# A change to a kernel

A Trainium2 kernel in raw Bass. Each change is traced through the code before it is run; then its result is given, and at the end why.

## The inputs

From the reference program:

~~~python
kernel_name = 'mk_lm_tower_d1_tok_ids512_r4_312ec1'
~~~

The reference program's inputs, by name, type and shape:

~~~text
x: int32 [128, 128]
L0_tok_pos_table: float32 [512, 128]
L0_tok_nest_table: float32 [16, 128]
L0_tok_seg_table: float32 [8, 128]
L0_tok_W: float32 [384, 128]
L0_attn_wq: float32 [128, 8, 64]
L0_attn_bq: float32 [8, 64]
L0_attn_wk: float32 [128, 8, 64]
L0_attn_bk: float32 [8, 64]
L0_attn_wv: float32 [128, 8, 64]
L0_attn_bv: float32 [8, 64]
L0_attn_wo: float32 [8, 64, 128]
L0_attn_bo: float32 [128]
L0_ffn_router_w: float32 [8, 128]
L0_ffn_router_b: float32 [8]
L0_ffn_fc1_w: float32 [8, 512, 128]
L0_ffn_fc1_b: float32 [8, 512]
L0_ffn_fc2_w: float32 [8, 128, 256]
L0_ffn_fc2_b: float32 [8, 128]
~~~

## The kernel

This version passes the check below. Parts that the changes do not touch are left out, as marked.

~~~python
import numpy as np
import concourse.bass as bass
from concourse import mybir
from concourse.alu_op_type import AluOpType as ALU
from contextlib import ExitStack
S = 128
D = 128
HEADS, HD = 8, 64
PAIRS = HEADS // 2
NEST, SEG = 16, 8
PARTS = 3
CODES = PARTS * (NEST + SEG)
EXPERTS, HID = 8, 256
FC1 = 2 * HID
GB = 4
OB = 2 * GB
BLK = 256
ROW = D + 3
TOPK = 2
LISTS = TOPK * EXPERTS
XBUFS = 8
WBUFS = 4
NEG_INF = -10000000000.0
HUGE = 3.0e38
EPS = 1e-5
LEAD = 64
SW_LEAD = 16
def octet_steps(previous):
    steps = []
    def late(*step):
        if step[1] >= 0 or previous:
            steps.append(step)
    for k in range(OB):
        half, n = k // GB, k % GB
        g = half - 1
        steps.append(("scores", k))
        steps.append(("query", half + 1, n))
        late("scale1", k - 1)
        steps.append(("max", k))
        steps.append(("value", half + 1, n))
        steps.append(("key", half + 1, n))
        late("probsT", k - 1)
        steps.append(("exp", k, 0))
        late("project", k - 2)
        late("mix", k - 1)
        if n == 0:
            late("route_choose", g - 1)
            late("route_ranks", g - 1)
        elif n == 1:
            late("route_rows", g - 1)
            late("route_norm", g)
        elif n == 2:
            late("route_scale", g)
            late("route_normT", g)
        elif n == 3:
            late("route_logits", g)
        steps.append(("scale0", k))
        if n == 0:
            steps.append(("onehot", half + 2))
        elif n == 1:
            steps.append(("embed", half + 2))
            late("route_weight", g - 1)
            late("scatter", g - 1, 0, 2)
        elif n == 2:
            steps.append(("norm", half + 2))
            late("scatter", g - 1, 2, 5)
        elif n == 3:
            steps.append(("normT", half + 2))
            steps.append(("residual", half + 1))
            late("scatter", g - 1, 5, TOPK * GB)
        steps.append(("exp", k, 1))
    return steps
def last_steps():
    return [(st[0], st[1] + (OB if st[0] in ("project", "probsT", "mix", "scale1") else 2), *st[2:])
            for st in octet_steps(True) if st[1] < 0]
def first_steps():
    return ([(w, g) for g in range(2) for w in ("onehot", "embed", "norm", "normT")] + [("residual", 0)] +
            [(w, 0, n) for n in range(PAIRS) for w in ("query", "value", "key")])
def build(nc, a, out, codes_dram, xs, pads, spare, nseq):
    F32, F32R, BF16, I32 = mybir.dt.float32, mybir.dt.float32r, mybir.dt.bfloat16, mybir.dt.int32
    ACT = mybir.ActivationFunctionType
    AX = mybir.AxisListType.X
    groups = nseq // GB
    octets = nseq // OB
    U32 = mybir.dt.uint32
    NT = nseq * S
    PH = NT // BLK + EXPERTS
    R = NT + BLK
    PR = EXPERTS * (R + BLK)
    BLOCKS = TOPK * PR // BLK
    TRASH = LISTS + EXPERTS
    ctx = ExitStack()
    with ctx:
        def sb(name, shape, dt=F32):
            return ctx.enter_context(nc.sbuf_tensor(name, shape, dt))
        def sem(name):
            return ctx.enter_context(nc.semaphore(name))
        led = []
        def led_sem(name):
            s = sem(name)
            led.append(s)
            return s
# ... lines 103 to 120 left out
        onehot = sb("onehot", [CODES, GB * S], BF16)
        h = [sb(f"h{i}", [S, GB, D]) for i in range(2)]
        stats = sb("stats", [S, GB, 6]); moments = sb("moments", [S, GB, 2])
# ... lines 124 to 131 left out
        def scratch(room, parts, cols, dt=F32):
            at = taken[room]
            n = cols // 2 if dt == BF16 else cols
            taken[room] += n
            t = v[room][0:parts].rearrange("p a b -> p (a b)")[:, at:at + n]
            return t if dt == F32 else t.bitcast(dt)
# ... lines 138 to 140 left out
        codes_sb = scratch(0, nseq, 2 * S, BF16).rearrange("p (a s) -> p a s", a=2)
# ... lines 142 to 149 left out
        probsT = sb("probsT", [S, HEADS, S])
        mixedT = sb("mixedT", [128, PAIRS, S])
        h2 = [sb(f"h2_{i}", [S, GB, D]) for i in range(2)]
        residual = [sb(f"residual{i}", [S, GB, D]) for i in range(2)]
        earlier = sb("earlier", [128, 128], BF16)
        ones = sb("ones", [128, 128], BF16)
        expert_no = sb("expert_no", [S, EXPERTS])
        region = sb("region", [S, TOPK, EXPERTS])
        w_router = sb("w_router", [D, EXPERTS]); bias_r = sb("bias_r", [S, EXPERTS])
# ... lines 159 to 161 left out
        x2T = sb("x2T", [D, GB * S])
        logits = sb("logits", [S, GB, EXPERTS]); top = sb("top", [S, GB, EXPERTS]); top_at = sb("top_at", [S, GB, EXPERTS], U32)
        top_no = sb("top_no", [S, GB, TOPK]); chosen = sb("chosen", [S, TOPK, GB, EXPERTS], BF16)
        gap = sb("gap", [S, GB]); gap_exp = sb("gap_exp", [S, GB]); gap_one = sb("gap_one", [S, GB])
        ranks = sb("ranks", [S, 2, TOPK, GB, EXPERTS]); filled = sb("filled", [S, GB + 1, TOPK, EXPERTS])
# ... lines 167 to 189 left out
        ps = ctx.enter_context(nc.psum_tensor("ps", [128, 8, 512], F32))
        SCORES, PROBST, MIX, QUERY, KEY, VALUE = 0, 2, 4, 5, 6, 7
        s_const = sem("s_const"); s_x = sem("s_x"); s_w = sem("s_w"); s_wqkv = sem("s_wqkv"); s_codes = sem("s_codes")
        s_codes_out = sem("s_codes_out"); s_pads = sem("s_pads"); s_pads_out = sem("s_pads_out"); s_pool = sem("s_pool"); s_dve = sem("s_dve"); s_table_ps = sem("s_table_ps")
# ... lines 194 to 213 left out
        logits_ready = led_sem("logits_ready"); top_ready = led_sem("top_ready"); top_at_ready = led_sem("top_at_ready")
# ... lines 215 to 218 left out
        filled_step = led_sem("filled_step"); rows_a = led_sem("rows_a"); rows_b = led_sem("rows_b"); rows_c = led_sem("rows_c")
# ... lines 220 to 234 left out
        def carry_wait(eng):
            eng.sem_inc(wait_carried, 1)
        XB, H1, H2, YB = [0, 7], [1, 3], [2, 4], [5, 6]
        @block.sync
        def _(sp):
# ... lines 240 to 255 left out
            sp.dma_start(w2[:], a["w2"]).then_inc(s_w1, 16)
            sp.dma_start(w_router[:], a["wr"]).then_inc(s_w1, 16)
            sp.dma_start(bias_r[:], a["br"].broadcast_to([S, EXPERTS])).then_inc(s_w1, 16)
            sp.dma_start(b2_raw[:], a["b2"].broadcast_to([2, EXPERTS * D])).then_inc(s_w1, 16)
            sp.wait_ge(s_codes, 2)
            cd = codes_dram.rearrange("k (b s) -> b k s", s=S)
            sp.dma_start(cd[0:nseq], codes_sb[:]).then_inc(s_codes_out, 16)
            sp.dma_start(cd[nseq:nseq + OB], codes_sb[0:OB]).then_inc(s_codes_out, 16)
            sp.wait_ge(s_codes_out, 32)
            def load_codes(G, par):
                sp.wait_ge(onehot_ready, LEAD + G - 1)
                sp.dma_start(code_rows[par][0:PARTS * NEST], codes_dram[0:1, bass.ds(G * GB * S, GB * S)].broadcast_to([PARTS * NEST, GB * S])).then_inc(codes_in[par], 16)
                sp.dma_start(code_rows[par][PARTS * NEST:CODES], codes_dram[1:2, bass.ds(G * GB * S, GB * S)].broadcast_to([PARTS * SEG, GB * S])).then_inc(codes_in[par], 16)
            def octet(o, steps):
                for st in steps:
                    if st == ("scores", 0):
                        load_codes(2 * o + 2, 0)
                    if st == ("scores", 4):
                        load_codes(2 * o + 3, 1)
                    if st[0] == "route_norm":
                        G = 2 * o + st[1]
                        sp.wait_ge(h2_ready, LEAD + GB * (G + 1))
                        sp.dma_start(hview[G], h2[st[1] % 2][:]).then_inc(h2_stored[st[1] % 2], 16)
            def pad():
                sp.wait_ge(ends_ready, LEAD + 1)
                sp.wait_ge(s_trash, 16 * 4)
                carry_wait(sp)
                for n in range(LISTS):
                    end = sp.value_load(ends[0:1, n:n + 1], min_val=0, max_val=TOPK * PR - BLK)
                    sp.dma_start(xs[bass.ds(end, BLK)], pads[n]).then_inc(padded, 16)
                sp.wait_ge(padded, LEAD + 16 * LISTS)
                for par in range(2):
                    sp.wait_ge(scattered[par], SW_LEAD + 16 * TOPK * GB * octets)
                sp.wait_ge(table_ready, LEAD + 1)
                sp.wait_ge(s_w1lo, 2)
            def load_block(i, j):
                n = XBUFS * i + j
                sp.wait_ge(added[j], SW_LEAD + 32 * i)
                carry_wait(sp)
                sp.wait_ge(h2_full, LEAD + n - WBUFS + 1)
                carry_wait(sp)
                entry = sp.value_load(table[0:1, bass.ds(n, 1)], min_val=0, max_val=16 * (BLOCKS - 1) + EXPERTS - 1)
                first = nc.s_assert_within((entry >> 4) * BLK, 0, (BLOCKS - 1) * BLK)
                e = nc.s_assert_within(entry & 15, 0, EXPERTS - 1)
                sp.dma_start(xt[j], xs[bass.ds(first, BLK)].rearrange("(p r) c -> p r c", r=2)).then_inc(xt_in[j], 16)
                sp.dma_start(b1_now[j][:], a["b1"][bass.ds(e * 128, 128)]).then_inc(xt_in[j], 16)
                sp.dma_start(w1_now[j % WBUFS][:].bitcast(F32), w1_parts[:, bass.ds(e, 1)].bitcast(F32).rearrange("p a b c -> p (a b) c")).then_inc(w1_in[j % WBUFS], 16)
            load_codes(0, 0)
            load_codes(1, 1)
            for n in range(3):
# ... lines 306 to 309 left out
                else:
                    for k in range(TOPK):
                        idle = xs[k * PR + EXPERTS * R:(k + 1) * PR].rearrange("(n p r) c -> p n (r c)", n=EXPERTS, r=2)
                        sp.dma_start(idle, rows).then_inc(s_trash, 16)
                sp.wait_ge(s_trash, 16 * (n + 1) if n < TOPK else 16 * 4)
                if n < TOPK:
                    sp.sem_inc(s_pads_out, 1)
            octet(0, octet_steps(False))
            with sp.Fori(1, octets) as o:
                octet(o, octet_steps(True))
            octet(octets - 1, last_steps())
            pad()
            with sp.Fori(0, TOPK * PH // XBUFS) as i:
# ... lines 323 to 329 left out
        def _(pool):
            own = [0]
            def link(ins):
                own[0] += 1
                ins.then_inc(p_own, 1)
                pool.wait_ge(p_own, own[0])
# ... lines 336 to 358 left out
            pool.iota(small[:, 0:1], pattern=[[0, 1]], base=0, channel_multiplier=1,
                      allow_small_or_imprecise_dtypes=True).then_inc(s_const, 1)
            def step(o, st):
                kind, i = st[0], st[1]
                if kind == "embed":
                    G = 2 * o + i
                    pool.wait_ge(moments_ready, LEAD + G + 1)
                    pool.wait_ge(normed_ready, LEAD + G)
                    carry_wait(pool)
                    pool.tensor_scalar(var_eps[:], moments[:, :, 1], EPS, None, ALU.add).then_inc(var_ready, 1)
                    pool.wait_ge(var_ready, LEAD + G + 1)
                    pool.tensor_tensor(rstd[:], var_eps[:], minus_half[:], ALU.pow).then_inc(rstd_ready, 1)
                elif kind == "route_norm":
                    G = 2 * o + i
                    pool.wait_ge(moments2_ready, LEAD + G + 1)
                    pool.wait_ge(normed2_ready, LEAD + G)
                    carry_wait(pool)
                    pool.tensor_scalar(var_eps2[:], moments2[:, :, 1], EPS, None, ALU.add).then_inc(var2_ready, 1)
                    pool.wait_ge(var2_ready, LEAD + G + 1)
                    pool.tensor_tensor(rstd2[:], var_eps2[:], minus_half[:], ALU.pow).then_inc(rstd2_ready, 1)
                    pool.wait_ge(scattered[i % 2], SW_LEAD + 16 * TOPK * GB * (o + (i - i % 2) // 2))
                    pool.wait_ge(token_ready, LEAD + G)
                    carry_wait(pool)
                    pool.tensor_scalar(normed2[i % 2][:, :, D + 2:ROW].bitcast(I32), normed2[1 - i % 2][:, :, D + 2:ROW].bitcast(I32),
                                       float(GB * S), None, ALU.add).then_inc(token_ready, 1)
                elif kind == "scale0":
                    b, par = OB * o + i, i % 2
                    pool.wait_ge(inv0_ready, LEAD + b + 1)
                    carry_wait(pool)
                    pool.tensor_tensor(probs[par][:, 0:4], probs[par][:, 0:4], inv_sums[par][:, 0:4].unsqueeze(2).broadcast_to([S, 4, S]),
                                       ALU.mult).then_inc(scaled0, 1)
                elif kind == "residual":
                    G = 2 * o + i
                    pool.wait_ge(embedded, LEAD + G + 1)
                    pool.wait_ge(h2_ready, LEAD + GB * (G - 1))
                    pool.tensor_tensor(residual[i % 2][:], h[i % 2][:], bias_o[:].unsqueeze(1).broadcast_to([S, GB, D]),
                                       ALU.add).then_inc(residual_ready, 1)
                elif kind == "route_ranks":
                    G = 2 * o + i
                    pool.wait_ge(ranks_ready, LEAD + G + 1)
                    for j in range(GB):
                        pool.tensor_tensor(filled[:, j + 1], filled[:, j], ranks[:, 1, :, j], ALU.add).then_inc(filled_step, 1)
                        pool.wait_ge(filled_step, LEAD + GB * G + j + 1)
                    pool.tensor_tensor(rows_f[:], ranks[:, 0], filled[:, 0:GB].rearrange("p j k e -> p k j e"), ALU.add).then_inc(rows_c, 1)
                    pool.wait_ge(rows_c, LEAD + G + 1)
                    pool.wait_ge(rows_b, LEAD + G)
                    carry_wait(pool)
                    pool.tensor_tensor(rows_2[:], rows_f[:], chosen[:], ALU.mult).then_inc(rows_a, 1)
                    pool.tensor_copy(filled[:, 0], filled[:, GB]).then_inc(filled_next, 1)
                elif kind == "scatter":
                    G, par = 2 * o + i, i % 2
                    pool.wait_ge(row_ready, LEAD + G + 1)
                    pool.wait_ge(weight1_ready, LEAD + G + 1)
                    pool.wait_ge(token_ready, LEAD + G + 1)
                    pool.wait_ge(normed2_ready, LEAD + G + 1)
                    carry_wait(pool)
                    for k, j in [divmod(n, GB) for n in range(st[2], st[3])]:
                        pool.indirect_dma_start(xs, bass.IndirectOffsetOnAxis(ap=row[par][:, k, j:j + 1].bitcast(U32), axis=0),
                                                normed2[par][:, j], None).then_inc(scattered[par], 16)
# ... lines 418 to 428 left out
            pool.wait_ge(filled_start, LEAD + 1)
            for st in first_steps():
                step(0, st)
            for st in octet_steps(False):
                step(0, st)
            with pool.Fori(1, octets) as o:
                for st in octet_steps(True):
                    step(o, st)
            steps = last_steps()
            n = steps.index(("route_ranks", 1)) + 1
            for st in steps[:n]:
                step(octets - 1, st)
            pool.wait_ge(filled_next, LEAD + 2 * octets)
            pool.tensor_copy(ends[:], filled[0:1, 0].rearrange("p k e -> p (k e)")).then_inc(ends_ready, 1)
            for st in steps[n:]:
# ... lines 444 to 457 left out
        def _(act):
# ... lines 459 to 462 left out
            def halve(n, z):
                act.wait_ge(x3T_full, LEAD + n + 1)
                act.wait_ge(h2_full, LEAD + n - 1)
                nc.scalar.copy(x3_hi[z], ps[:, XB[z], 0:BLK]).then_inc(x3hi_ready, 1)
            def block_of(n, j, last=False):
                z = j % 2
                act.wait_ge(h1_full, LEAD + n + 1)
                act.wait_ge(actT_ready, LEAD + 2 * (n - 1))
                for f in range(2):
                    nc.scalar.activation(gate[z][:, f], ps[:, H1[z], f * BLK:(f + 1) * BLK], ACT.Silu,
                                         bias=b1_now[j][:, f:f + 1]).then_inc(gate_ready, 1)
                    if f == 0 and not last:
                        halve(n + 1, 1 - z)
            def step(o, st):
                kind, i = st[0], st[1]
                if kind == "normT":
                    G, par = 2 * o + i, i % 2
                    act.wait_ge(normT_full, LEAD + G + 1)
                    act.wait_ge(v_full, LEAD + GB * (G - 1))
                    act.wait_ge(qk_full, LEAD + 2 * PAIRS * (G - 1))
                    nc.scalar.copy(xT_hi[par][:], ps[:, VALUE]).then_inc(xhi_ready, 1)
                elif kind in ("query", "key"):
                    G, par, pair = 2 * o + i, i % 2, st[2]
                    n = 2 * pair + (kind == "key")
                    act.wait_ge(qk_full, LEAD + 2 * PAIRS * G + n + 1)
                    if n == 0:
                        act.wait_ge(scores_full, LEAD + GB * (G - 1))
                    if kind == "query":
                        nc.scalar.activation(qT[par][:, pair], ps[:, QUERY], ACT.Identity, bias=bias_q8[:, pair:pair + 1],
                                             scale=HD ** -0.5).then_inc(qk_ready, 1)
                    else:
                        nc.scalar.activation(kT[par][:, pair], ps[:, KEY], ACT.Identity, bias=bias_qk[:, 1, pair:pair + 1],
                                             scale=1.0).then_inc(qk_ready, 1)
                elif kind == "value":
                    G, par, j = 2 * o + i, i % 2, st[2]
                    act.wait_ge(v_full, LEAD + GB * G + j + 1)
                    act.wait_ge(mix_full, LEAD + GB * (G - 2) + j + 1)
                    nc.scalar.copy(v[par][:, j], ps[:, VALUE]).then_inc(v_ready, 1)
                elif kind == "route_normT":
                    G = 2 * o + i
                    act.wait_ge(x2T_full, LEAD + G + 1)
                    act.wait_ge(logits_full, LEAD + G)
                    nc.scalar.copy(x2T[:], ps[:, KEY]).then_inc(x2T_ready, 1)
                elif kind == "exp":
                    b, par, half = OB * o + i, i % 2, st[2]
                    if half == 0:
                        act.wait_ge(max_ready, LEAD + b + 1)
                        act.wait_ge(pTb_full, LEAD + b - 1)
                    for n in range(half * PAIRS, (half + 1) * PAIRS):
                        ins = nc.scalar.activation(probs[par][:, n], masked[par][:, n], ACT.Exp, bias=neg_max[par][:, n:n + 1],
                                                   scale=1.0, accum_out=sums[par][:, n:n + 1])
                    ins.then_inc(probs_ready if half else exp0_ready, 1)
                elif kind == "probsT":
                    b = OB * o + i
                    act.wait_ge(pTa_full, LEAD + b + 1)
                    act.wait_ge(mix_full, LEAD + b)
                    nc.scalar.copy(probsT[:, 0:4], ps[:, PROBST]).then_inc(pTa_ready, 1)
                elif kind == "route_ranks":
                    G = 2 * o + i
                    act.wait_ge(gap_ready, LEAD + G + 1)
                    act.wait_ge(weight1_ready, LEAD + G)
                    nc.scalar.activation(gap_exp[:], gap[:], ACT.Exp).then_inc(gap_exp_ready, 1)
                elif kind == "mix":
                    b = OB * o + i
                    act.wait_ge(mix_full, LEAD + b + 1)
                    act.wait_ge(project_full, LEAD + b)
                    nc.scalar.copy(mixedT[:], ps[:, MIX]).then_inc(mixT_ready, 1)
            for st in first_steps():
                step(0, st)
            act.wait_ge(s_w1, 16 * 6)
            act.wait_ge(s_ones, 1)
            nc.scalar.copy(ones_r[:], ones_f[:]).then_inc(s_bhi, 1)
            nc.scalar.copy(b2_hi[:], b2_raw[:]).then_inc(s_bhi, 1)
            for n in range(2):
                nc.scalar.copy(w1_parts[:, n * EXPERTS // 2:(n + 1) * EXPERTS // 2, 0], w1_raw[n][:]).then_inc(s_w1hi, 1)
            act.wait_ge(s_w1lo, 2)
            for st in octet_steps(False):
                step(0, st)
            with act.Fori(1, octets) as o:
                for st in octet_steps(True):
                    step(o, st)
            for st in last_steps():
                step(octets - 1, st)
            nc.scalar.activation(table_in[:], zeros[:, 0:1], ACT.Silu).then_inc(silu_in, 1)
            act.wait_ge(silu_in, LEAD + 1)
            halve(0, 0)
            with act.Fori(0, TOPK * PH // XBUFS - 1) as i:
# ... lines 550 to 554 left out
        def _(dve):
            own = [0]
            def link(ins):
                own[0] += 1
                ins.then_inc(s_dve, 1)
                dve.wait_ge(s_dve, own[0])
            V = nc.vector
# ... lines 562 to 612 left out
            def step(o, st):
                kind, i = st[0], st[1]
                G, b, par = 2 * o + i, OB * o + i, i % 2
                if kind == "onehot":
                    dve.wait_ge(codes_in[par], LEAD + 16 * (G - par + 2))
                    dve.wait_ge(embed_full, LEAD + G)
                    V.tensor_scalar(onehot[:], code_rows[par][:], part_code[:], None, ALU.is_equal).then_inc(onehot_ready, 1)
                elif kind == "embed":
                    dve.wait_ge(embed_full, LEAD + G + 1)
                    dve.wait_ge(residual_ready, LEAD + G - 1)
                    V.tensor_tensor(h[par][:], ps[:, VALUE].rearrange("p (j d) -> p j d", j=GB),
                                    pos_emb[:].unsqueeze(1).broadcast_to([S, GB, D]), ALU.add).then_inc(embedded, 1)
                    dve.wait_ge(embedded, LEAD + G + 1)
                    dve.wait_ge(normed_ready, LEAD + G)
                    for j in range(GB):
                        ins = V.bn_stats(stats[:, j], h[par][:, j])
                    ins.then_inc(bn_done, 1)
                    dve.wait_ge(bn_done, LEAD + G + 1)
                    carry_wait(dve)
                    for j in range(GB):
                        ins = V.bn_aggr(moments[:, j], stats[:, j])
# ... lines 634 to 638 left out
                        ins = V.tensor_scalar(normed[:, j], h[par][:, j], moments[:, j, 0:1], rstd[:, j:j + 1],
                                              ALU.subtract, ALU.mult)
                    ins.then_inc(normed_ready, 1)
                elif kind == "normT":
                    dve.wait_ge(xhi_ready, LEAD + G + 1)
                    V.tensor_tensor(xT_lo[par][:], ps[:, VALUE], xT_hi[par][:].bitcast(F32), ALU.subtract).then_inc(xlo_ready, 1)
                elif kind == "scores":
                    dve.wait_ge(scores_full, LEAD + b + 1)
# ... lines 647 to 695 left out
                elif kind == "route_logits":
                    dve.wait_ge(logits_full, LEAD + G + 1)
                    dve.wait_ge(top_at_ready, LEAD + G)
                    V.tensor_tensor(logits[:], ps[:, KEY, 0:GB * EXPERTS].rearrange("p (j e) -> p j e", j=GB),
                                    bias_r[:].unsqueeze(1).broadcast_to([S, GB, EXPERTS]), ALU.add).then_inc(logits_ready, 1)
                    dve.wait_ge(logits_ready, LEAD + G + 1)
                    dve.wait_ge(gap_ready, LEAD + G)
                    carry_wait(dve)
                    for j in range(GB):
                        ins = V.max(top[:, j], logits[:, j])
# ... lines 706 to 731 left out
                elif kind == "route_ranks":
                    dve.wait_ge(ranks_full, LEAD + G + 1)
                    dve.wait_ge(rows_c, LEAD + G)
                    V.tensor_copy(ranks[:], ps[:, KEY, 0:2 * TOPK * GB * EXPERTS].rearrange("p (a k j e) -> p a k j e", a=2, k=TOPK, j=GB)).then_inc(ranks_ready, 1)
                elif kind == "route_rows":
                    dve.wait_ge(rows_a, LEAD + G + 1)
                    dve.wait_ge(row_ready, LEAD + G)
# ... lines 739 to 742 left out
            def group_turn(o, i):
                return o + (0 if i >= 0 else -1)
# ... lines 745 to 747 left out
                def link(ins):
                    n[0] += 1
                    ins.then_inc(table_own, 1)
                    dve.wait_ge(table_own, LEAD + n[0])
# ... lines 752 to 770 left out
            def rest(n, z):
                dve.wait_ge(x3hi_ready, LEAD + n + 1)
                V.tensor_tensor(x3_lo[z], ps[:, XB[z], 0:BLK], x3_hi[z].bitcast(F32), ALU.subtract).then_inc(x3lo_ready, 1)
            def give(k, i, j):
                dve.wait_ge(fc2_full, LEAD + XBUFS * i + j + 1)
                dve.wait_ge(added[j], SW_LEAD + 32 * i)
                V.tensor_tensor(y[j][:], ps[:, YB[j % 2], 0:BLK].rearrange("p (r d) -> p r d", r=2),
                                xt[j][:, :, D + k:D + k + 1].broadcast_to([S, 2, D]), ALU.mult).then_inc(y_ready, 1)
            def block_of(n, j, last=False):
                z = j % 2
                dve.wait_ge(h2_full, LEAD + n + 1)
                dve.wait_ge(fc2_full, LEAD + n - 1)
                for f in range(2):
                    dve.wait_ge(gate_ready, LEAD + 2 * n + f + 1)
                    V.scalar_tensor_tensor(actT[z][:, f], ps[:, H2[z], f * BLK:(f + 1) * BLK], b1_now[j][:, 2 + f:3 + f], gate[z][:, f],
                                           ALU.add, ALU.mult).then_inc(actT_ready, 1)
                    if f == 0 and not last:
                        rest(n + 1, 1 - z)
# ... lines 789 to 796 left out
                dve.wait_ge(s_w1hi, n + 1)
                es = slice(n * EXPERTS // 2, (n + 1) * EXPERTS // 2)
                V.tensor_tensor(w1_parts[:, es, 1], w1_raw[n][:], w1_parts[:, es, 0].bitcast(F32), ALU.subtract).then_inc(s_w1lo, 1)
            for st in octet_steps(False):
                step(0, st)
            with dve.Fori(1, octets) as o:
                for st in octet_steps(True):
                    step(o, st)
            for st in last_steps():
                step(octets - 1, st)
# ... lines 807 to 832 left out
        def _(pe):
            T = nc.tensor
# ... lines 835 to 846 left out
            def three(dst, w_hi_, w_lo_, x_hi_, x_lo_):
                T.matmul(dst, w_hi_, x_hi_, start=True, stop=False)
                T.matmul(dst, w_hi_, x_lo_, start=False, stop=False)
                return T.matmul(dst, w_lo_, x_hi_, start=False, stop=True)
            def step(o, st, first=False):
                kind, i = st[0], st[1]
                G, b, par = 2 * o + i, OB * o + i, i % 2
                if kind == "embed":
                    if first:
                        pe.wait_ge(xlo_ready, LEAD + G)
                    else:
                        pe.wait_ge(v_ready, LEAD + GB * (G - 1) + 2)
                    pe.wait_ge(onehot_ready, LEAD + G + 1)
                    for j in range(GB):
                        ins = T.matmul(ps[:, VALUE, j * D:(j + 1) * D], onehot[:, j * S:(j + 1) * S], code_table[:],
                                       start=True, stop=True)
                    ins.then_inc(embed_full, 1)
                elif kind == "normT":
                    if not first:
                        pe.wait_ge(v_ready, LEAD + GB * G)
                    pe.wait_ge(normed_ready, LEAD + G + 1)
                    for j in range(GB):
                        ins = T.transpose(ps[:, VALUE, j * S:(j + 1) * S], normed[:, j], ident[:])
                    ins.then_inc(normT_full, 1)
                elif kind == "query":
# ... lines 872 to 875 left out
                    if not first:
                        pe.wait_ge(h2_ready, LEAD + GB * (G - 1) + pair - 2)
                    cols = slice(pair * 128, (pair + 1) * 128)
                    three(ps[:, QUERY], w_hi[:, 0, cols], w_lo[:, 0, cols], xT_hi[par][:], xT_lo[par][:]).then_inc(qk_full, 1)
                elif kind == "key":
                    pair = st[2]
                    pe.wait_ge(qk_ready, LEAD + 2 * PAIRS * G + 2 * pair)
                    if not first and pair == 0:
                        pe.wait_ge(logits_ready, LEAD + G - 2)
                    elif not first and pair == 1:
                        pe.wait_ge(ranks_ready, LEAD + G - 2)
                    elif not first and pair == 3:
                        pe.wait_ge(x2T_ready, LEAD + G - 1)
                    cols = slice(pair * 128, (pair + 1) * 128)
                    three(ps[:, KEY], w_hi[:, 1, cols], w_lo[:, 1, cols], xT_hi[par][:], xT_lo[par][:]).then_inc(qk_full, 1)
                elif kind == "value":
                    j = st[2]
                    pe.wait_ge(v_ready, LEAD + GB * G + j)
                    if j == 2:
                        pe.wait_ge(embedded, LEAD + G + 2)
                    cols = slice(j * S, (j + 1) * S)
                    three(ps[:, VALUE], xT_hi[par][:, cols], xT_lo[par][:, cols], w_hi[:, 2], w_lo[:, 2]).then_inc(v_full, 1)
                elif kind == "scores":
                    j, gp = i % GB, (i // GB) % 2
                    if j == 0:
                        pe.wait_ge(qk_ready, LEAD + 2 * PAIRS * (2 * o + i // GB + 1))
                    pe.wait_ge(masked_ready, LEAD + b)
                    cols = slice(j * S, (j + 1) * S)
# ... lines 904 to 940 left out
                        ins = T.matmul(ps[:, QUERY, 0:D], mixedT[:, n], w_o[:, n], start=(n == 0), stop=(n == PAIRS - 1))
                    ins.then_inc(project_full, 1)
                elif kind == "route_normT":
                    if i < 1:
                        pe.wait_ge(qk_ready, LEAD + 2 * PAIRS * (G + 2) + 6)
                    pe.wait_ge(ranks_ready, LEAD + G)
                    pe.wait_ge(normed2_ready, LEAD + G + 1)
                    for j in range(GB):
                        ins = T.transpose(ps[:, KEY, j * S:(j + 1) * S], normed2[par][:, j, 0:D], ident[:])
                    ins.then_inc(x2T_full, 1)
                elif kind == "route_logits":
                    if i < 1:
                        pe.wait_ge(qk_ready, LEAD + 2 * PAIRS * (G + 2) + 8)
                    pe.wait_ge(s_w1, 16 * 6)
                    pe.wait_ge(x2T_ready, LEAD + G + 1)
                    for j in range(GB):
                        ins = T.matmul(ps[:, KEY, j * EXPERTS:(j + 1) * EXPERTS], x2T[:, j * S:(j + 1) * S], w_router[:],
                                       start=True, stop=True)
                    ins.then_inc(logits_full, 1)
                elif kind == "route_ranks":
                    if i < 0:
                        pe.wait_ge(qk_ready, LEAD + 2 * PAIRS * (G + 3) + 2)
                    pe.wait_ge(chosen_ready, LEAD + TOPK * (G + 1))
                    n = TOPK * GB * EXPERTS
                    T.matmul(ps[:, KEY, 0:n], earlier[:], chosen[:].rearrange("p k j e -> p (k j e)"), start=True, stop=True)
                    T.matmul(ps[:, KEY, n:2 * n], ones[:], chosen[:].rearrange("p k j e -> p (k j e)"), start=True,
                             stop=True).then_inc(ranks_full, 1)
            def rows_in(n, i, j):
                z = j % 2
                pe.wait_ge(xt_in[j], LEAD + 32 * (i + 1))
                pe.wait_ge(x3lo_ready, LEAD + n - 1)
                for r in range(2):
                    ins = T.transpose(ps[:, XB[z], r * S:(r + 1) * S], xt[j][:, r, 0:D], ident[:])
                ins.then_inc(x3T_full, 1)
            def fc1(i, j, side):
                z, bank, full = j % 2, (H1, H2)[side], (h1_full, h2_full)[side]
                for f in range(2):
                    cols = slice(side * HID + f * 128, side * HID + (f + 1) * 128)
                    ins = three(ps[:, bank[z], f * BLK:(f + 1) * BLK], w1_now[j % WBUFS][:, 0, cols], w1_now[j % WBUFS][:, 1, cols],
                                x3_hi[z], x3_lo[z])
                ins.then_inc(full, 1)
            def fc2(n, j, e):
                z = j % 2
                pe.wait_ge(actT_ready, LEAD + 2 * (n + 1))
                pe.wait_ge(y_ready, LEAD + n - 1)
                T.matmul(ps[:, YB[z], 0:BLK], ones_r[:], b2_parts[:, bass.ds(e * D, D)].unsqueeze(1).broadcast_to([2, 2, D]), start=True, stop=False)
                for half in range(2):
                    for r in range(2):
                        ins = T.matmul(ps[:, YB[z], r * D:(r + 1) * D], actT[z][:, half, r * S:(r + 1) * S],
                                       w2[:, bass.ds(e * 2 * D + half * D, D)], start=False, stop=(half == 1 and r == 1))
                ins.then_inc(fc2_full, 1)
# ... lines 992 to 1004 left out
                    fc2(n - 1, (j - 1) % XBUFS, entry & (EXPERTS - 1))
            for st in first_steps():
                step(0, st, first=True)
            for st in octet_steps(False):
                step(0, st)
            with pe.Fori(1, octets) as o:
                for st in octet_steps(True):
                    step(o, st)
            for st in last_steps():
                step(octets - 1, st)
            pe.wait_ge(ranks_ready, LEAD + 2 * octets)
            pe.wait_ge(table_ready, LEAD + 1)
            pe.wait_ge(s_blo, 1)
# ... lines 1018 to 1029 left out
def kernel(**i):
# ... lines 1031 to 1034 left out
    nseq = i["x"].shape[0]
# ... lines 1036 to 1052 left out
    a = {k: nc.dram_tensor("in_" + k, v.shape, mybir.dt.from_np(v.dtype), kind="ExternalInput").ap() for k, v in laid.items()}
    tokens = nseq * S
    out = nc.dram_tensor("out_h", (tokens + (LISTS + EXPERTS) * BLK, D), mybir.dt.float32, kind="ExternalOutput").ap()
    xs = nc.dram_tensor("xs", (LISTS * (tokens + 2 * BLK), ROW), mybir.dt.float32, kind="Internal").ap()
    pads = nc.dram_tensor("pads", (LISTS, BLK, ROW), mybir.dt.float32, kind="Internal").ap()
    spare = nc.dram_tensor("spare", (2 + XBUFS, D), mybir.dt.float32, kind="Internal").ap()
    codes = nc.dram_tensor("codes", (2, (nseq + OB) * S), mybir.dt.bfloat16, kind="Internal").ap()
    build(nc, a, out, codes, xs, pads, spare, nseq)
    r = run(nc, [{"in_" + k: v for k, v in laid.items()}], core_ids=[0])
    return r.results[0]["out_h"][0:tokens].reshape(nseq, S, D)
~~~

## The check

Each version is built for the chip and then run in the instruction-level simulator with its race detector on. The run must end, and the outputs must be finite and agree with the reference within bounds. A version can fail by a data race, a semaphore race, a deadlock, NaN or inf, wrong values, a read of memory that it has not written, or a refusal by the build. The simulator fills memory that was never written with NaN and refuses most reads of bytes that still belong to an earlier tile.

## Change 1, to the kernel above

~~~diff
--- before.py
+++ after.py
@@ -25,56 +25,68 @@
 EPS = 1e-5
 LEAD = 64
 SW_LEAD = 16
-def octet_steps(previous):
+PER_SEQUENCE = ("project", "probsT", "mix", "scale1")
+def octet_steps(octets_done):
     steps = []
     def late(*step):
-        if step[1] >= 0 or previous:
+        if step[1] + octets_done * (OB if step[0] in PER_SEQUENCE else 2) >= 0:
             steps.append(step)
     for k in range(OB):
         half, n = k // GB, k % GB
-        g = half - 1
         steps.append(("scores", k))
         steps.append(("query", half + 1, n))
         late("scale1", k - 1)
         steps.append(("max", k))
         steps.append(("value", half + 1, n))
         steps.append(("key", half + 1, n))
+        if n == 0:
+            steps.append(("embed", half + 2))
+        elif n == 1:
+            late("route_logits", half - 2)
+        elif n == 2:
+            steps.append(("normT", half + 2))
+        elif n == 3:
+            late("route_ranks", half - 2)
         late("probsT", k - 1)
+        late("project", k - 2)
         steps.append(("exp", k, 0))
-        late("project", k - 2)
         late("mix", k - 1)
         if n == 0:
-            late("route_choose", g - 1)
-            late("route_ranks", g - 1)
+            late("route_normT", half - 2)
+            steps.append(("stats", half + 2))
+            late("route_rows", half - 3)
         elif n == 1:
-            late("route_rows", g - 1)
-            late("route_norm", g)
+            steps.append(("norm", half + 2))
+            late("route_top", half - 2)
         elif n == 2:
-            late("route_scale", g)
-            late("route_normT", g)
+            steps.append(("xlo", half + 2))
+            late("route_choose", half - 2)
+            late("route_norm", half - 1)
         elif n == 3:
-            late("route_logits", g)
+            steps.append(("onehot", half + 3))
+            late("route_scale", half - 1)
+            late("route_weight", half - 2)
         steps.append(("scale0", k))
         if n == 0:
-            steps.append(("onehot", half + 2))
+            late("scatter", half - 3, 0, 3)
         elif n == 1:
-            steps.append(("embed", half + 2))
-            late("route_weight", g - 1)
-            late("scatter", g - 1, 0, 2)
+            late("scatter", half - 3, 3, 6)
         elif n == 2:
-            steps.append(("norm", half + 2))
-            late("scatter", g - 1, 2, 5)
+            late("scatter", half - 3, 6, TOPK * GB)
         elif n == 3:
-            steps.append(("normT", half + 2))
             steps.append(("residual", half + 1))
-            late("scatter", g - 1, 5, TOPK * GB)
         steps.append(("exp", k, 1))
     return steps
 def last_steps():
-    return [(st[0], st[1] + (OB if st[0] in ("project", "probsT", "mix", "scale1") else 2), *st[2:])
-            for st in octet_steps(True) if st[1] < 0]
+    steps = []
+    for t in (1, 2):
+        for st in octet_steps(3):
+            turn = OB if st[0] in PER_SEQUENCE else 2
+            if st[1] + (t - 1) * turn < 0:
+                steps.append((st[0], st[1] + t * turn, *st[2:]))
+    return steps
 def first_steps():
-    return ([(w, g) for g in range(2) for w in ("onehot", "embed", "norm", "normT")] + [("residual", 0)] +
+    return ([(w, g) for g in range(2) for w in ("onehot", "embed", "stats", "norm", "normT", "xlo")] + [("onehot", 2), ("residual", 0)] +
             [(w, 0, n) for n in range(PAIRS) for w in ("query", "value", "key")])
 def build(nc, a, out, codes_dram, xs, pads, spare, nseq):
     F32, F32R, BF16, I32 = mybir.dt.float32, mybir.dt.float32r, mybir.dt.bfloat16, mybir.dt.int32
@@ -260,7 +272,7 @@
             sp.wait_ge(s_codes, 2)
             cd = codes_dram.rearrange("k (b s) -> b k s", s=S)
             sp.dma_start(cd[0:nseq], codes_sb[:]).then_inc(s_codes_out, 16)
-            sp.dma_start(cd[nseq:nseq + OB], codes_sb[0:OB]).then_inc(s_codes_out, 16)
+            sp.dma_start(cd[nseq:nseq + 2 * OB], codes_sb[0:2 * OB]).then_inc(s_codes_out, 16)
             sp.wait_ge(s_codes_out, 32)
             def load_codes(G, par):
                 sp.wait_ge(onehot_ready, LEAD + G - 1)
@@ -269,9 +281,9 @@
             def octet(o, steps):
                 for st in steps:
                     if st == ("scores", 0):
-                        load_codes(2 * o + 2, 0)
+                        load_codes(2 * o + 3, 1)
                     if st == ("scores", 4):
-                        load_codes(2 * o + 3, 1)
+                        load_codes(2 * o + 4, 0)
                     if st[0] == "route_norm":
                         G = 2 * o + st[1]
                         sp.wait_ge(h2_ready, LEAD + GB * (G + 1))
@@ -314,9 +326,11 @@
                 sp.wait_ge(s_trash, 16 * (n + 1) if n < TOPK else 16 * 4)
                 if n < TOPK:
                     sp.sem_inc(s_pads_out, 1)
-            octet(0, octet_steps(False))
-            with sp.Fori(1, octets) as o:
-                octet(o, octet_steps(True))
+            load_codes(2, 0)
+            for o in range(2):
+                octet(o, octet_steps(o))
+            with sp.Fori(2, octets) as o:
+                octet(o, octet_steps(2))
             octet(octets - 1, last_steps())
             pad()
             with sp.Fori(0, TOPK * PH // XBUFS) as i:
@@ -360,7 +374,7 @@
                       allow_small_or_imprecise_dtypes=True).then_inc(s_const, 1)
             def step(o, st):
                 kind, i = st[0], st[1]
-                if kind == "embed":
+                if kind == "stats":
                     G = 2 * o + i
                     pool.wait_ge(moments_ready, LEAD + G + 1)
                     pool.wait_ge(normed_ready, LEAD + G)
@@ -376,6 +390,8 @@
                     pool.tensor_scalar(var_eps2[:], moments2[:, :, 1], EPS, None, ALU.add).then_inc(var2_ready, 1)
                     pool.wait_ge(var2_ready, LEAD + G + 1)
                     pool.tensor_tensor(rstd2[:], var_eps2[:], minus_half[:], ALU.pow).then_inc(rstd2_ready, 1)
+                elif kind == "route_scale":
+                    G = 2 * o + i
                     pool.wait_ge(scattered[i % 2], SW_LEAD + 16 * TOPK * GB * (o + (i - i % 2) // 2))
                     pool.wait_ge(token_ready, LEAD + G)
                     carry_wait(pool)
@@ -429,10 +445,11 @@
             pool.wait_ge(filled_start, LEAD + 1)
             for st in first_steps():
                 step(0, st)
-            for st in octet_steps(False):
-                step(0, st)
-            with pool.Fori(1, octets) as o:
-                for st in octet_steps(True):
+            for o in range(2):
+                for st in octet_steps(o):
+                    step(o, st)
+            with pool.Fori(2, octets) as o:
+                for st in octet_steps(2):
                     step(o, st)
             steps = last_steps()
             n = steps.index(("route_ranks", 1)) + 1
@@ -536,10 +553,11 @@
             for n in range(2):
                 nc.scalar.copy(w1_parts[:, n * EXPERTS // 2:(n + 1) * EXPERTS // 2, 0], w1_raw[n][:]).then_inc(s_w1hi, 1)
             act.wait_ge(s_w1lo, 2)
-            for st in octet_steps(False):
-                step(0, st)
-            with act.Fori(1, octets) as o:
-                for st in octet_steps(True):
+            for o in range(2):
+                for st in octet_steps(o):
+                    step(o, st)
+            with act.Fori(2, octets) as o:
+                for st in octet_steps(2):
                     step(o, st)
             for st in last_steps():
                 step(octets - 1, st)
@@ -622,6 +640,7 @@
                     dve.wait_ge(residual_ready, LEAD + G - 1)
                     V.tensor_tensor(h[par][:], ps[:, VALUE].rearrange("p (j d) -> p j d", j=GB),
                                     pos_emb[:].unsqueeze(1).broadcast_to([S, GB, D]), ALU.add).then_inc(embedded, 1)
+                elif kind == "stats":
                     dve.wait_ge(embedded, LEAD + G + 1)
                     dve.wait_ge(normed_ready, LEAD + G)
                     for j in range(GB):
@@ -639,7 +658,7 @@
                         ins = V.tensor_scalar(normed[:, j], h[par][:, j], moments[:, j, 0:1], rstd[:, j:j + 1],
                                               ALU.subtract, ALU.mult)
                     ins.then_inc(normed_ready, 1)
-                elif kind == "normT":
+                elif kind == "xlo":
                     dve.wait_ge(xhi_ready, LEAD + G + 1)
                     V.tensor_tensor(xT_lo[par][:], ps[:, VALUE], xT_hi[par][:].bitcast(F32), ALU.subtract).then_inc(xlo_ready, 1)
                 elif kind == "scores":
@@ -696,8 +715,9 @@
                 elif kind == "route_logits":
                     dve.wait_ge(logits_full, LEAD + G + 1)
                     dve.wait_ge(top_at_ready, LEAD + G)
-                    V.tensor_tensor(logits[:], ps[:, KEY, 0:GB * EXPERTS].rearrange("p (j e) -> p j e", j=GB),
+                    V.tensor_tensor(logits[:], ps[:, VALUE, 0:GB * EXPERTS].rearrange("p (j e) -> p j e", j=GB),
                                     bias_r[:].unsqueeze(1).broadcast_to([S, GB, EXPERTS]), ALU.add).then_inc(logits_ready, 1)
+                elif kind == "route_top":
                     dve.wait_ge(logits_ready, LEAD + G + 1)
                     dve.wait_ge(gap_ready, LEAD + G)
                     carry_wait(dve)
@@ -732,7 +752,7 @@
                 elif kind == "route_ranks":
                     dve.wait_ge(ranks_full, LEAD + G + 1)
                     dve.wait_ge(rows_c, LEAD + G)
-                    V.tensor_copy(ranks[:], ps[:, KEY, 0:2 * TOPK * GB * EXPERTS].rearrange("p (a k j e) -> p a k j e", a=2, k=TOPK, j=GB)).then_inc(ranks_ready, 1)
+                    V.tensor_copy(ranks[:], ps[:, VALUE, 0:2 * TOPK * GB * EXPERTS].rearrange("p (a k j e) -> p a k j e", a=2, k=TOPK, j=GB)).then_inc(ranks_ready, 1)
                 elif kind == "route_rows":
                     dve.wait_ge(rows_a, LEAD + G + 1)
                     dve.wait_ge(row_ready, LEAD + G)
@@ -797,10 +817,11 @@
                 dve.wait_ge(s_w1hi, n + 1)
                 es = slice(n * EXPERTS // 2, (n + 1) * EXPERTS // 2)
                 V.tensor_tensor(w1_parts[:, es, 1], w1_raw[n][:], w1_parts[:, es, 0].bitcast(F32), ALU.subtract).then_inc(s_w1lo, 1)
-            for st in octet_steps(False):
-                step(0, st)
-            with dve.Fori(1, octets) as o:
-                for st in octet_steps(True):
+            for o in range(2):
+                for st in octet_steps(o):
+                    step(o, st)
+            with dve.Fori(2, octets) as o:
+                for st in octet_steps(2):
                     step(o, st)
             for st in last_steps():
                 step(octets - 1, st)
@@ -855,7 +876,7 @@
                     if first:
                         pe.wait_ge(xlo_ready, LEAD + G)
                     else:
-                        pe.wait_ge(v_ready, LEAD + GB * (G - 1) + 2)
+                        pe.wait_ge(v_ready, LEAD + GB * (G - 1) + 1)
                     pe.wait_ge(onehot_ready, LEAD + G + 1)
                     for j in range(GB):
                         ins = T.matmul(ps[:, VALUE, j * D:(j + 1) * D], onehot[:, j * S:(j + 1) * S], code_table[:],
@@ -863,7 +884,7 @@
                     ins.then_inc(embed_full, 1)
                 elif kind == "normT":
                     if not first:
-                        pe.wait_ge(v_ready, LEAD + GB * G)
+                        pe.wait_ge(v_ready, LEAD + GB * (G - 1) + 3)
                     pe.wait_ge(normed_ready, LEAD + G + 1)
                     for j in range(GB):
                         ins = T.transpose(ps[:, VALUE, j * S:(j + 1) * S], normed[:, j], ident[:])
@@ -880,19 +901,21 @@
                 elif kind == "key":
                     pair = st[2]
                     pe.wait_ge(qk_ready, LEAD + 2 * PAIRS * G + 2 * pair)
-                    if not first and pair == 0:
-                        pe.wait_ge(logits_ready, LEAD + G - 2)
-                    elif not first and pair == 1:
-                        pe.wait_ge(ranks_ready, LEAD + G - 2)
-                    elif not first and pair == 3:
-                        pe.wait_ge(x2T_ready, LEAD + G - 1)
+                    if pair == 1:
+                        pe.wait_ge(x2T_ready, LEAD + G - 2)
                     cols = slice(pair * 128, (pair + 1) * 128)
                     three(ps[:, KEY], w_hi[:, 1, cols], w_lo[:, 1, cols], xT_hi[par][:], xT_lo[par][:]).then_inc(qk_full, 1)
                 elif kind == "value":
                     j = st[2]
                     pe.wait_ge(v_ready, LEAD + GB * G + j)
-                    if j == 2:
+                    if j == 0:
+                        pe.wait_ge(ranks_ready, LEAD + G - 3)
+                    elif j == 1:
                         pe.wait_ge(embedded, LEAD + G + 2)
+                    elif j == 2:
+                        pe.wait_ge(logits_ready, LEAD + G - 2)
+                    else:
+                        pe.wait_ge(xlo_ready, LEAD + G + 2)
                     cols = slice(j * S, (j + 1) * S)
                     three(ps[:, VALUE], xT_hi[par][:, cols], xT_lo[par][:, cols], w_hi[:, 2], w_lo[:, 2]).then_inc(v_full, 1)
                 elif kind == "scores":
@@ -941,29 +964,30 @@
                         ins = T.matmul(ps[:, QUERY, 0:D], mixedT[:, n], w_o[:, n], start=(n == 0), stop=(n == PAIRS - 1))
                     ins.then_inc(project_full, 1)
                 elif kind == "route_normT":
-                    if i < 1:
-                        pe.wait_ge(qk_ready, LEAD + 2 * PAIRS * (G + 2) + 6)
-                    pe.wait_ge(ranks_ready, LEAD + G)
+                    if i < 0:
+                        pe.wait_ge(qk_ready, LEAD + 2 * PAIRS * (G + 3) + 2)
+                    pe.wait_ge(x2T_ready, LEAD + G)
                     pe.wait_ge(normed2_ready, LEAD + G + 1)
                     for j in range(GB):
                         ins = T.transpose(ps[:, KEY, j * S:(j + 1) * S], normed2[par][:, j, 0:D], ident[:])
                     ins.then_inc(x2T_full, 1)
                 elif kind == "route_logits":
-                    if i < 1:
-                        pe.wait_ge(qk_ready, LEAD + 2 * PAIRS * (G + 2) + 8)
+                    if i < 0:
+                        pe.wait_ge(v_ready, LEAD + GB * (G + 3) + 2)
+                    pe.wait_ge(ranks_ready, LEAD + G)
                     pe.wait_ge(s_w1, 16 * 6)
                     pe.wait_ge(x2T_ready, LEAD + G + 1)
                     for j in range(GB):
-                        ins = T.matmul(ps[:, KEY, j * EXPERTS:(j + 1) * EXPERTS], x2T[:, j * S:(j + 1) * S], w_router[:],
+                        ins = T.matmul(ps[:, VALUE, j * EXPERTS:(j + 1) * EXPERTS], x2T[:, j * S:(j + 1) * S], w_router[:],
                                        start=True, stop=True)
                     ins.then_inc(logits_full, 1)
                 elif kind == "route_ranks":
                     if i < 0:
-                        pe.wait_ge(qk_ready, LEAD + 2 * PAIRS * (G + 3) + 2)
+                        pe.wait_ge(v_ready, LEAD + GB * (G + 3) + 4)
                     pe.wait_ge(chosen_ready, LEAD + TOPK * (G + 1))
                     n = TOPK * GB * EXPERTS
-                    T.matmul(ps[:, KEY, 0:n], earlier[:], chosen[:].rearrange("p k j e -> p (k j e)"), start=True, stop=True)
-                    T.matmul(ps[:, KEY, n:2 * n], ones[:], chosen[:].rearrange("p k j e -> p (k j e)"), start=True,
+                    T.matmul(ps[:, VALUE, 0:n], earlier[:], chosen[:].rearrange("p k j e -> p (k j e)"), start=True, stop=True)
+                    T.matmul(ps[:, VALUE, n:2 * n], ones[:], chosen[:].rearrange("p k j e -> p (k j e)"), start=True,
                              stop=True).then_inc(ranks_full, 1)
             def rows_in(n, i, j):
                 z = j % 2
@@ -1005,10 +1029,11 @@
                     fc2(n - 1, (j - 1) % XBUFS, entry & (EXPERTS - 1))
             for st in first_steps():
                 step(0, st, first=True)
-            for st in octet_steps(False):
-                step(0, st)
-            with pe.Fori(1, octets) as o:
-                for st in octet_steps(True):
+            for o in range(2):
+                for st in octet_steps(o):
+                    step(o, st)
+            with pe.Fori(2, octets) as o:
+                for st in octet_steps(2):
                     step(o, st)
             for st in last_steps():
                 step(octets - 1, st)
@@ -1056,7 +1081,7 @@
     xs = nc.dram_tensor("xs", (LISTS * (tokens + 2 * BLK), ROW), mybir.dt.float32, kind="Internal").ap()
     pads = nc.dram_tensor("pads", (LISTS, BLK, ROW), mybir.dt.float32, kind="Internal").ap()
     spare = nc.dram_tensor("spare", (2 + XBUFS, D), mybir.dt.float32, kind="Internal").ap()
-    codes = nc.dram_tensor("codes", (2, (nseq + OB) * S), mybir.dt.bfloat16, kind="Internal").ap()
+    codes = nc.dram_tensor("codes", (2, (nseq + 2 * OB) * S), mybir.dt.bfloat16, kind="Internal").ap()
     build(nc, a, out, codes, xs, pads, spare, nseq)
     r = run(nc, [{"in_" + k: v for k, v in laid.items()}], core_ids=[0])
     return r.results[0]["out_h"][0:tokens].reshape(nseq, S, D)
~~~

### Trace

1. Hunks in order.
- `octet_steps`/`last_steps`/`first_steps`: three-stage routing (half-1, half-2, half-3). `embed` is split into `embed`/`stats` and `normT` into `normT`/`xlo`; `route_logits` is split, giving `route_top`. `onehot` moves to half+3, with `("onehot", 2)` in the prologue.
- SP: 16 tail rows of `codes_dram`; `load_codes(2o+3, 1)` and `(2o+4, 0)`; `load_codes(2, 0)` before the octets; two unrolled octets; `Fori(2, octets)`.
- Pool: `stats` renamed from `embed`; token copy moved into `route_scale`; loop unrolled.
- ACT: loop unrolled.
- DVE: the kind splits; `logits` and `ranks` now read bank 7 (VALUE).
- PE: new waits in `embed`, `normT`, `key`, `value`, `route_*`; logits and ranks matmuls now write VALUE.
- `codes` DRAM grows to `nseq + 2*OB` sequences.

2. Step coverage. `late` keeps a step when `step[1] + octets_done*turn >= 0`. Octet 0 keeps i>=0, octet 1 keeps i>=-2, and octet 2 keeps every i down to -3. In octet 2, half 0, `route_rows` has i=-3, so G=1. Group 0's came at octet 1, half 1 (i=-2, G=0). No gap there.
Tail, with o=octets-1: the loop ended `route_rows`/`scatter` at i=-2 (G=2·octets-4). `last_steps` t=1 gives half-3 → i=-1, 0, and t=2 admits only -3+2<0, giving i=1. `route_normT`/`logits`/`top`/`choose`/`ranks`/`weight` get 0, 1; `route_norm` and `route_scale` get 1. Of the per-sequence steps, `project` gets 6, 7 and the others get 7. Each is covered exactly once. `steps.index(("route_ranks", 1))` exists, from half 1 of t=1.

3. VALUE bank, steady half with G=half+1. The order on PE is value0(G), embed(G+1), value1, route_logits(G-3), value2, normT(G+1), value3, route_ranks(G-3), value0(G+1).
- embed E=G+1 waits `v_ready` 4(E-1)+1: value0 copied out.
- value1 waits `embedded` G+2: group G+1 read.
- route_logits waits `v_ready` 4(G_r+3)+2 = 4G+2.
- value2 waits `logits_ready` G-2: group G-3 read.
- normT waits `v_ready` 4(E-1)+3.
- value3 waits `xlo_ready` G+2; xlo follows `xhi_ready`, so the ACT reader is covered as well.
- route_ranks waits `v_ready` 4G+4.
- value0 of G+1 waits `ranks_ready` (G+1)-3 = G-2.
Every writer meets its predecessor's last reader, so no PE write can collide with an ACT or DVE read in this bank.
First trips: G=0 asks for `ranks_ready` LEAD-3 and `logits_ready` LEAD-2, already met. It also asks for `embedded` 2 and `xlo_ready` 2, which the prologue supplies. In octet 1, value2 with G=4 asks for `logits_ready` 2, and groups 0 and 1 have run by then.

4. VALUE in the tail. Does `route_logits` i=0, which skips the `v_ready` wait, overwrite something live? It waits `ranks_ready` G, so the previous ranks were read. Those ranks were written after `v_ready` 4(G+2)+4 (G here being the tail group) and after value3's xlo wait. `route_ranks` i=0 overwrites logits, but `chosen_ready` is a DVE consequence of that logits read. Covered.

5. KEY bank (6). key0, then route_normT(half-2) waits `qk_ready` 8(G_r+3)+2: key0 copied. key1 waits `x2T_ready` G-2: group G-3 copied. For G=3 that is count 1, group 0, issued in octet 1, half 0.
Tail: `route_normT` i=0 has no `qk_ready` wait, while the last occupant is key3 of the last octet. Is ACT's copy of it finished? In `last_steps`, k=0 places `probsT` 7 before it on PE. Those transposes consume probabilities made by ACT `exp` 7, which the list puts after ACT's key3 copy; ACT is strict FIFO as the Trainium skill describes its queue, and this code signals a group of exps through its last one. The wait inside PE's `probsT` lies in left-out lines, and the order rests on it. This place is thinner than the others, without a fault visible.

6. Prologue of codes. `("onehot", 2)` waits `codes_in[0]` 16(2-0+2)=64, so two loads of 32. `load_codes(2, 0)` waits `onehot_ready` 1, so onehot 0 has consumed `code_rows[0]`, having itself waited for 32: the increments cannot mix.
Octet o loads 2o+3, needing onehot 2o+1, made in octet o-1 half 0 (i=3), or in the prologue when o=0. It loads 2o+4 needing onehot 2o+2, made in octet o-1 half 1 or the prologue. DVE then uses 2o+3 at half 0, n=3, and 2o+4 at half 1.
The largest load is group `groups+2`, ending at sequence nseq+12, within nseq+16, and the rows are written. `codes_sb[0:16]` needs nseq of at least 16; nseq is `x.shape[0]`, 128.

7. Can `load_codes(2, 0)` sit too late on SP? It follows the pads and trash DMA waits, and DVE now stalls on it inside `first_steps`. If the pad source were produced by DVE after `first_steps`, a cycle would exist. The pad source and lines 306 to 309 are left out. Printed DVE and ACT work after the prologue is only the weight splitting, on `s_w1hi`/`s_w1lo`. Pool's prologue needs DVE only for groups 0 and 1. No cycle is shown.

8. Cross-engine order within a half. Pool `stats` at n=0 waits `moments_ready` from DVE `stats` at the same place; DVE `norm` comes at n=1. PE `normT` at n=2 needs `normed_ready`; ACT `normT`, then DVE `xlo`, are both at n=2; value3 comes at n=3. PE `route_normT` at n=0 needs `normed2_ready` from `route_scale` one half earlier. ACT copies x2T at n=0 before PE logits at n=1. `route_top` n=1, `route_choose` n=2, `route_ranks` n=3; ACT's `gap_exp` runs in `route_ranks`, before DVE `route_weight`. Every wait points to an earlier list position or to an earlier engine at the same one.

9. Buffers. `h[par]`: embed E waits `residual_ready` E-1, so residual E-2 has read it; DVE's own norm reads are covered through `normed_ready`, PE's `normT` and `embed_full`. `xT_hi[par]`: `v_full` and `qk_full` through group E-2, complete at n=2. `onehot` waits `embed_full` G, and embed half+2 is at n=0. x2T: ACT waits `logits_full` G. `normed2`: pool `route_scale` of half-1 waits for scatters of half-3, issued at n=0 to 2 of the same half before it on pool. For i=-1 the count is o-1 prior groups of odd parity, which is right; i=0 gives o, and i=1 in the tail gives o. DVE's own waits are left out.

10. `group_turn` gives o-1 for every negative i, which would be wrong at i=-3. Its callers are left out, so no fault follows from the printed lines.

11. Block phase. Bank 7 is reused as XB[1]. PE waits `ranks_ready` 2·octets, now the last VALUE read. KEY (6) was last read as x2T, which precedes logits and ranks. Operands keep the same shapes: logits and ranks take at most 128 fp32 columns per partition, inside one bank.

12. Weighing. The riskiest new access is the VALUE bank shared by seven writers, closed by the `value` waits together with the `v_ready` waits. Remaining doubt lies in left-out waits: SP's pad loop, the callers of `group_turn`, and PE `probsT`. The forecast is a pass, with deadlock as the next most likely outcome.

Verdict before the run: it passes the check (chance of passing: 75 in 100).

### Result

The version failed with a data race.

~~~text
RaceCondition: Single-core race (core 0)
READ(filled) without proper synchronization with prior op WRITE(filled) which is Pool instruction #818, but this READ is only synchronized with Pool instructions through #817.
Prior Instruction I-1513 :  PL TensorCopy out=[dt.float32@filled_set:[[80, 128], [1, 16]]] in=[dt.float32@filled_set+64:[[80, 128], [1, 16]]]  update:S[filled_next]++1
Current Instruction I-1558 :  PL TensorTensor wait:S[ranks_ready]>=96 out=[dt.float32@filled_set+16:[[80, 128], [1, 16]]] in=[dt.float32@filled_set:[[80, 128], [1, 16]], dt.float32@ranks_set+64:[[128, 128], [32, 2], [1, 8]]] op=AluOpType.add  update:S[filled_step]++1
~~~

## Trying a fix

Pool's `route_ranks` ends by copying `filled[:, GB]` into `filled[:, 0]` (`filled_next`, Pool #818); the next group's first add reads slot 0 behind `ranks_ready` alone. `ranks_ready>=96` is 64 + 31 + 1: group 31. The copy is group 30's. In the loop a later self-wait, `var_ready` in `stats`, happens to cover it. In the tail, `route_ranks` 0 and 1 come in the two halves of t=1, with no `stats` between, and the one `route_norm` comes before `route_ranks` 0. The moved steps set this off; the old order put `route_norm`, with its `var2_ready` wait, between them. `row_ready` leads back only to `rows_a`, #817. The repair must order the copy before the read: `filled_next` at LEAD + G does so for every group, unlike a cover in `last_steps` alone.

~~~diff
--- before.py
+++ after.py
@@ -412,4 +412,5 @@
                 elif kind == "route_ranks":
                     G = 2 * o + i
+                    pool.wait_ge(filled_next, LEAD + G)
                     pool.wait_ge(ranks_ready, LEAD + G + 1)
                     for j in range(GB):
~~~

Each group increments `filled_next` once, so before group G the count is LEAD + G; the existing wait for LEAD + 2 * octets agrees. Group 0 passes at once, and later groups wait only for an earlier Pool copy, so no cycle arises. The wait precedes the `ranks_ready` wait, leaving that one on the add. The remaining risk is a second tail race, likely in DVE or PE lines left out, that this early stop hid. Chance of passing: 77 in 100.

The patched version passed the check.

The run confirms that the wait closes the reported pair and that no second fault follows; it was not run on a chip. The patch cures the fault: the wait needs just the earlier copies and leaves the new step order whole. It gives up only a start of the next group's adds before that copy completes. "`row_ready` leads back only to `rows_a`" is likely, not shown: the line that increments `row_ready` is left out.

## Why change 1 failed

The rule that decides the case comes from the message: Pool issue order alone does not order a read after the write before it; a wait that leads back, directly or through another engine, to the completion of that write or of a later Pool compute instruction, or an explicit drain, must stand between. Before the change the self-waits of `stats` (then part of `embed`) and `route_norm` supplied this by accident.

Both operands start at partition 0, so each Q7 core rereads what it wrote. The Trainium skill's GPSIMD page states the stale-read hazard for a different core. This pair is not of that kind, so what the run shows is the checker's objection, not a wrong value on a chip.

The trace in hindsight. Step 2 counted the tail steps and found each "covered exactly once", but did not ask which Pool self-waits vanish between two tail `route_ranks`. Step 9 checked `h`, `xT_hi`, `onehot`, x2T and `normed2`, and never visited `filled`.

The printed code showed it: in the failing version the only printed Pool wait on the copy's semaphore is `pool.wait_ge(filled_next, LEAD + 2 * octets)`, after the last group.

Step 12 speaks of seven VALUE writers, while step 3 lists eight writes per half: four `value`, plus `embed`, `route_logits`, `normT` and `route_ranks`. It also put the remaining doubt in left-out waits, while the fault stood in printed lines. It named deadlock as the next most likely outcome, for which step 7 shows no printed cycle, and no step weighed a race between two Pool compute instructions.

Step 7 also calls the printed DVE and ACT work after the prologue only the weight splitting, on `s_w1hi`/`s_w1lo`. ACT's copies into `ones_r` and `b2_hi`, which signal `s_bhi`, are printed there too; the failure does not come from them.

To carry over. When steps are reordered or split in a software pipeline, list for the drain the waits left between each loop-carried write and its next read on the same engine, and check that one of them leads back to that write or to a later compute instruction of that engine, or that an explicit drain instruction stands between. On Pool, a wait that covered the pair by accident in the loop may be absent there.
